# A change to a kernel

A Trainium2 kernel in Tile for eight cores. Each change is traced through the code before it is run; then its result is given, and at the end why.

## The inputs

From the reference program:

~~~python
kernel_name = 'mk_conv_seq_d2_conv_nchw64_06bdce'
~~~

The reference program's inputs, by name, type and shape, before any split over the cores:

~~~text
x: bfloat16 [16, 64, 64, 64]
L0_conv_wq: bfloat16 [64, 64, 1, 1]
L0_conv_q_gamma: bfloat16 [64]
L0_conv_q_beta: bfloat16 [64]
L0_conv_q_mean: bfloat16 [64]
L0_conv_q_var: bfloat16 [64]
L0_conv_wk: bfloat16 [64, 64, 3, 3]
L0_conv_k_gamma: bfloat16 [64]
L0_conv_k_beta: bfloat16 [64]
L0_conv_k_mean: bfloat16 [64]
L0_conv_k_var: bfloat16 [64]
L0_conv_wv: bfloat16 [64, 64, 1, 1]
L0_conv_v_gamma: bfloat16 [64]
L0_conv_v_beta: bfloat16 [64]
L0_conv_v_mean: bfloat16 [64]
L0_conv_v_var: bfloat16 [64]
L0_conv_pos_h: bfloat16 [64, 3, 1]
L0_conv_pos_w: bfloat16 [64, 1, 3]
L0_conv_o_gamma: bfloat16 [64]
L0_conv_o_beta: bfloat16 [64]
L0_conv_o_mean: bfloat16 [64]
L0_conv_o_var: bfloat16 [64]
L1_conv_Wg: bfloat16 [32, 64]
L1_conv_bg: bfloat16 [32]
L1_conv_Wt: bfloat16 [32, 64]
L1_conv_bt: bfloat16 [32]
L1_conv_Wp: bfloat16 [32, 64]
L1_conv_bp: bfloat16 [32]
L1_conv_Ww: bfloat16 [64, 32]
L1_conv_bw: bfloat16 [64]
~~~

## The kernel

This version passes the check below.

~~~python
import ml_dtypes
import numpy as np
import concourse.bass as bass
import concourse.tile as tile
from concourse import mybir
BF = mybir.dt.bfloat16
F32 = mybir.dt.float32
I32 = mybir.dt.int32
ACT = mybir.ActivationFunctionType
ALU = mybir.AluOpType
AX = mybir.AxisListType
EPS = 1e-5
BOUND = 60.0
def input_shard_spec():
    return {"x": (("core_a", "core_b", "hbm"), None, None, None)}
POOL_EARLY = (2, 5)
POOL_LATE = (2, 5, 8, 7, 4)
def _consts():
    ident = np.eye(128, dtype=np.float32)
    p = np.arange(128)
    ih = np.arange(16)
    m16 = ((p[:, None] // 64 == ih[None, :] // 8) & ((p[:, None] % 64) // 8 == ih[None, :] % 8)).astype(np.float32)
    sab = np.zeros((128, 2, 32), np.float32)
    sab[:, 0, :16] = m16
    sab[:, 1, 16:] = m16
    dsel = np.zeros((128, 2), np.float32)
    dsel[32, 0] = 1.0
    dsel[96, 1] = 1.0
    blk = np.zeros((128, 2), np.float32)
    blk[:64, 0] = 1.0
    blk[64:, 1] = 1.0
    ones = np.zeros((128, 128), np.float32)
    ones[0] = 1.0
    return np.concatenate([ident, -ident, sab.reshape(128, 64), dsel, blk, ones], axis=1)
def kernel(tc, ins, outs):
    nc = tc.nc
    out = outs[0]
    g = {k.replace("L0_conv_", "").replace("L1_conv_", ""): v for k, v in ins.items()}
    cst_np = _consts()
    NCST = cst_np.shape[1]
    cst_d = nc.inline_tensor(cst_np.astype(ml_dtypes.bfloat16), name="consts")
    with (
        tc.sbuf_pool(name="cst", bufs=1) as cp,
        tc.sbuf_pool(name="big", bufs=1) as bp,
        tc.sbuf_pool(name="work", bufs=2) as wp,
        tc.sbuf_pool(name="pp", bufs=4) as ppool,
        tc.tile_pool(name="dr", bufs=1, space=bass.MemoryType.DRAM) as dp,
        nc.allow_low_precision(reason="bf16 attention weights"),
    ):
        xd = [bp.tile([128, 64, 64], BF, name=f"xd{i}") for i in range(2)]
        cst = cp.tile([128, NCST], BF, name="cst")
        wk_n = cp.tile([64, 64, 9], BF, name="wk_n")
        wqv_n = cp.tile([64, 2, 64], BF, name="wqv_n")
        par = cp.tile([32, 128], BF, name="par")
        wl = cp.tile([96, 64], BF, name="wl")
        wwn = cp.tile([64, 128], BF, name="wwn")
        prx = cp.tile([32, 128], BF, name="prx")
        warm = cp.tile([1, 8], F32, name="warm")
        nc.vector.memset(par[:], 0.0)
        nc.vector.memset(prx[:], 0.0)
        nc.vector.memset(wwn[:], 0.0)
        nc.vector.memset(warm[:], 0.0)
        nc.scalar.activation(warm[:], warm[:], ACT.Exp)
        names = [n + s for n in "kqvo" for s in ("_var", "_gamma", "_beta", "_mean")]
        def pload(eng, dst, r, src, rep, n):
            eng.dma_start(
                out=dst[r : r + 1, :].rearrange("p (r c) -> p r c", r=rep)[:, :, 0:n],
                in_=src.unsqueeze(0).unsqueeze(0).broadcast_to([1, rep, n]),
            )
        def xload(eng, i, lo, r0, r1):
            s = g["x"][i]
            if lo == 0:
                eng.dma_start(out=xd[i][0:64, r0:r1, :], in_=s[:, r0:r1, :])
            else:
                r1 = min(r1, 63)
                eng.dma_start(out=xd[i][64:128, r0:r1, :], in_=s[:, r0 + 1 : r1 + 1, :])
        nc.sync.dma_start(out=wk_n[:], in_=g["wk"].rearrange("o i a b -> o i (a b)"))
        nc.scalar.dma_start(out=cst[:], in_=cst_d[:, :])
        for i in range(2):
            for lo in range(2):
                xload(nc.sync if lo else nc.scalar, i, lo, 0, 16)
        for k, nm in enumerate(("wq", "wv")):
            (nc.sync if k else nc.scalar).dma_start(out=wqv_n[:, k, :], in_=g[nm].rearrange("o i a b -> o (i a b)"))
        for r, nm in enumerate(names):
            pload(nc.gpsimd if r >= 8 else (nc.sync if r % 2 else nc.scalar), par, r, g[nm][:], 2, 64)
        for k, nm in enumerate(("pos_h", "pos_w")):
            for r in range(2):
                nc.gpsimd.dma_start(out=prx[3 * k : 3 + 3 * k, 64 * r : 64 * r + 64], in_=g[nm].rearrange("c a b -> (a b) c"))
        pload(nc.gpsimd, prx, 6, g["bt"][:], 4, 32)
        pload(nc.gpsimd, prx, 7, g["bw"][:], 2, 64)
        pload(nc.gpsimd, prx, 8, g["bg"][:], 2, 32)
        for i in range(2):
            for lo in range(2):
                xload(nc.sync, i, lo, 16, 32)
        for k, nm in enumerate(("Wt", "Wp", "Wg")):
            nc.sync.dma_start(out=wl[32 * k : 32 * k + 32, :], in_=g[nm][:, :])
        nc.sync.dma_start(out=wwn[:, 0:32], in_=g["Ww"][:, :])
        for i in range(2):
            for lo in range(2):
                xload(nc.sync, i, lo, 32, 64)
        ident = cst[:, 0:128]
        nident = cst[:, 128:256]
        sab = cst[:, 256:320].rearrange("p (a k) -> p a k", a=2)
        dsel = cst[:, 320:322]
        blk = cst[:, 322:324]
        ones = cst[0:1, 324:452]
        wc = cp.tile([128, 8, 64], BF, name="wc")
        wsc = cp.tile([64, 11, 64], BF, name="wsc")
        nc.vector.memset(wc[64:128, 3:8, :], 0.0)
        for i in range(2):
            nc.vector.memset(xd[i][64:128, 63, :], 0.0)
        kE = bp.tile([128, 66, 66], BF, name="kE")
        vE = bp.tile([128, 66, 66], BF, name="vE")
        vO = bp.tile([128, 66, 64], BF, name="vO")
        for t in (kE, vE):
            nc.vector.memset(t[:, 0, :], 0.0)
            nc.vector.memset(t[:, 65, :], 0.0)
            nc.vector.memset(t[:, 1:65, 0:1], 0.0)
            nc.vector.memset(t[:, 1:65, 65:66], 0.0)
        nc.vector.memset(vO[:, 0, :], 0.0)
        nc.vector.memset(vO[:, 65, :], 0.0)
        q = [bp.tile([128, 512], BF, name=f"q{c}") for c in range(8)]
        xm = [bp.tile([128, 512], BF, name=f"xm{c}") for c in range(8)]
        tha = bp.tile([128, 4096], BF, name="tha")
        fia = bp.tile([128, 4096], BF, name="fia")
        gta = bp.tile([128, 32, 2, 64], BF, name="gta")
        ysl = bp.tile([128, 4096], BF, name="ysl")
        wpr = cp.tile([128, 4, 128], BF, name="wpr")
        nc.vector.memset(wpr[:], 0.0)
        nc.vector.memset(gta[:, :, :, 32:64], 0.0)
        nc.vector.memset(gta[:, :, :, 32:33], 1.0)
        th = [tha[:, 512 * c : 512 * c + 512] for c in range(8)]
        fi = [fia[:, 512 * c : 512 * c + 512] for c in range(8)]
        gt = [gta[:, 4 * c : 4 * c + 4] for c in range(8)]
        with tc.psum_pool(name="ps", bufs=1) as psp:
            cnt = {"l0": 0, "f1": 0, "f2": 0, "acc": 0}
            st = {}
            def bank(b, shape, dtype, name):
                return psp.tile(shape, dtype, name=name, tag=f"{name}_{b}", offset=2048 * b)
            def l0t(shape, dtype, name):
                cnt["l0"] += 1
                return bank(cnt["l0"] % 2, shape, dtype, name)
            def mm2(o, w, rhs, start, stop):
                for h in range(2):
                    s = slice(64 * h, 64 * h + 64)
                    nc.tensor.matmul(o[s], w[:, s], rhs, start=start, stop=stop, skip_group_check=True)
            order = [(1, 0), (2, 0), (1, 1), (2, 1), (1, 2), (2, 2), (0, 0), (0, 1), (0, 2)]
            for n, (a, b) in enumerate(order):
                nc.vector.tensor_copy(wsc[:, n, :], wk_n[:, :, 3 * a + b])
            wtp = l0t([128, 8, 64], BF, "wtp")
            for k in range(3):
                nc.tensor.transpose(wtp[:, k, :], wsc[:, 2 * k : 2 * k + 2].rearrange("p a b -> p (a b)"), ident[:64, :64])
            for k in range(3):
                nc.tensor.transpose(wtp[0:64, 3 + k, :], wsc[:, 6 + k, :], ident[:64, :64])
            for k in range(2):
                nc.tensor.transpose(wtp[0:64, 6 + k, :], wqv_n[:, k, :], ident[:64, :64])
            nc.vector.tensor_copy(wc[:, 0:3, :], wtp[:, 0:3, :])
            nc.vector.tensor_copy(wc[0:64, 3:8, :], wtp[0:64, 3:8, :])
            prm = cp.tile([128, 16], F32, name="prm")
            prm2 = cp.tile([128, 32], F32, name="prm2")
            pv4 = prm[:].rearrange("p (n s) -> p n s", s=4)
            inv = cp.tile([128, 4], F32, name="inv")
            bia = cp.tile([128, 4], F32, name="bia")
            half = cp.tile([128, 4], F32, name="half")
            nc.vector.memset(half[:], -0.5)
            def bnw():
                prm_ps = bank(5, [128, 32], BF, "prm_ps")
                nc.tensor.transpose(prm_ps[:], par[:], ident[:32, :32])
                nc.vector.tensor_scalar(inv[:], prm_ps[:, 0:16].rearrange("p (n s) -> p n s", s=4)[:, :, 0], EPS, None, ALU.add)
                nc.vector.tensor_copy(prm[:], prm_ps[:, 0:16])
                nc.gpsimd.tensor_tensor(inv[:], inv[:], half[:], ALU.pow)
                nc.vector.tensor_tensor(inv[:], inv[:], pv4[:, :, 1], ALU.mult)
                nc.vector.tensor_tensor(bia[:], inv[:], pv4[:, :, 3], ALU.mult)
                nc.vector.tensor_tensor(bia[:], pv4[:, :, 2], bia[:], ALU.subtract)
            def bnw2():
                nc.vector.tensor_tensor(inv[:, 2:3], inv[:, 2:3], inv[:, 3:4], ALU.mult)
                nc.vector.tensor_tensor(bia[:, 2:3], bia[:, 2:3], inv[:, 3:4], ALU.mult)
            pos = cp.tile([128, 3, 3], F32, name="pos")
            pos9 = pos[:].rearrange("p a b -> p (a b)")
            def posw():
                px_ps = bank(6, [128, 32], BF, "px_ps")
                nc.tensor.transpose(px_ps[:], prx[:], ident[:32, :32])
                nc.vector.tensor_copy(prm2[:], px_ps[:])
                nc.vector.tensor_tensor(pos[:], prm2[:, 0:3].unsqueeze(2).broadcast_to([128, 3, 3]), prm2[:, 3:6].unsqueeze(1).broadcast_to([128, 3, 3]), ALU.add)
            bth = cp.tile([128, 1], F32, name="bth")
            bwv = cp.tile([128, 1], F32, name="bwv")
            bgc = cp.tile([128, 1], BF, name="bgc")
            wld = cp.tile([96, 2, 64], BF, name="wld")
            wtT, wpT, wgT, wwT = (wpr[:, k, :] for k in range(4))
            def projw():
                nc.vector.tensor_scalar(bth[:], prm2[:, 6:7], 0.5, None, ALU.mult)
                nc.vector.tensor_copy(wld[:], wl[:].unsqueeze(1).broadcast_to([96, 2, 64]))
                nc.vector.tensor_copy(wwn[:, 64:96], wwn[:, 0:32])
                tp = bank(7, [128, 8, 64], BF, "tp")
                tpf = tp[:].rearrange("p a b -> p (a b)")
                nc.tensor.transpose(tpf[:, 0:96], wld[:].rearrange("p r c -> p (r c)"), ident[:96, :96])
                nc.tensor.transpose(tpf[:, 128:192], wwn[:], ident[:64, :64])
                for i in range(2):
                    sl = slice(64 * i, 64 * i + 64)
                    for k in range(2):
                        nc.vector.tensor_scalar(
                            wpr[sl, k, sl].rearrange("p (r d) -> p r d", r=2),
                            tpf[sl, 32 * k : 32 * k + 32].unsqueeze(1).broadcast_to([64, 2, 32]),
                            0.5 if k == 0 else 1.0, None, ALU.mult,
                        )
                    nc.vector.tensor_copy(wpr[sl, 2, 32 * i : 32 * i + 32], tpf[sl, 64:96])
                    nc.vector.tensor_copy(wpr[sl, 3, sl], tpf[sl, 128:192])
                nc.vector.tensor_copy(bgc[:], prm2[:, 8:9])
                bps = bank(6, [128, 1], F32, "bps")
                nc.tensor.matmul(bps[:], wwT, bgc[:], start=True, stop=True)
                nc.vector.tensor_tensor(bwv[:], bps[:], prm2[:, 7:8], ALU.add)
            def convk(c, part):
                r0 = 8 * c
                if part == 0:
                    st["kp"] = l0t([128, 8, 64], F32, "kp")
                kp = st["kp"]
                taps = [(1, 1), (1, 0), (1, 2), (0, 0), (0, 1), (0, 2)]
                for n, (a, b) in list(enumerate(taps))[3 * part : 3 + 3 * part]:
                    widx = b if a == 1 else 3 + b
                    lo = r0 if a == 1 else r0 - 1
                    o0 = max(0, -lo)
                    c0, c1 = (1, 64) if b == 0 else ((0, 63) if b == 2 else (0, 64))
                    for i in range(2):
                        nc.tensor.matmul(
                            kp[64 * i : 64 * i + 64, o0:8, c0:c1], wc[:, widx, :], xd[i][:, lo + o0 : lo + 8, c0 + b - 1 : c1 + b - 1],
                            start=(n == 0), stop=(n == 5), skip_group_check=True,
                        )
            def convk_ev(c, act):
                r0 = 8 * c
                o = kE[:, r0 + 1 : r0 + 9, 1:65]
                if act:
                    nc.scalar.activation(o, st["kp"][:], ACT.Identity, bias=bia[:, 0:1], scale=inv[:, 0:1])
                else:
                    nc.vector.tensor_scalar(o, st["kp"][:], inv[:, 0:1], bia[:, 0:1], ALU.mult, ALU.add)
            def conv1(c, widx, name):
                t = l0t([128, 8, 64], F32, name)
                for i in range(2):
                    nc.tensor.matmul(t[64 * i : 64 * i + 64], wc[:, widx, :], xd[i][:, 8 * c : 8 * c + 8, :], start=True, stop=True, skip_group_check=True)
                return t
            def convq(c):
                qp = conv1(c, 6, "qp")
                nc.scalar.activation(q[c][:].rearrange("p (h w) -> p h w", w=64), qp[:], ACT.Relu, bias=bia[:, 1:2], scale=inv[:, 1:2])
            def convv(c, act):
                r0 = 8 * c
                vp = conv1(c, 7, "vp")
                vd = vE[:, r0 + 1 : r0 + 9, 1:65]
                if act:
                    nc.scalar.activation(vd, vp[:], ACT.Identity, bias=bia[:, 2:3], scale=inv[:, 2:3])
                else:
                    nc.vector.tensor_scalar(vd, vp[:], inv[:, 2:3], bia[:, 2:3], ALU.mult, ALU.add)
                nc.gpsimd.tensor_copy(vO[:, r0 + 1 : r0 + 9, :], vE[:, r0 + 1 : r0 + 9, 1:65])
            def kpos(c):
                r0 = 8 * c
                st["qk", c] = kq = wp.tile([128, 9, 8, 64], BF, name="kq")
                for t in range(9):
                    dy, dx = divmod(t, 3)
                    nc.vector.tensor_scalar(kq[:, t], kE[:, r0 + dy : r0 + dy + 8, dx : dx + 64], 0.0, pos9[:, t : t + 1], ALU.max, ALU.add)
            def qkp(c):
                kq = st["qk", c][:].rearrange("p t h w -> p t (h w)")
                nc.vector.tensor_tensor(kq, kq, q[c][:].unsqueeze(1).broadcast_to([128, 9, 512]), ALU.mult)
            def logits(c):
                kq = st["qk", c]
                lA = l0t([128, 5, 64], F32, "lA")
                lB = l0t([128, 5, 64], F32, "lB")
                for o, t0, t1 in ((lA, 0, 5), (lB, 5, 9)):
                    for b in range(2):
                        for r in range(4):
                            nc.tensor.matmul(
                                o[32 * r : 32 * r + 32, 0 : t1 - t0, :], sab[:, b, :], kq[:, t0:t1, 2 * r + b, :],
                                start=(b == 0), stop=(b == 1), skip_group_check=True, tile_position=(0, 32 * r),
                            )
                st["lg", c] = lA, lB
                mx = wp.tile([128, 2, 64], F32, name="mx")
                nm = wp.tile([128, 64], BF, name="nm")
                nc.vector.tensor_reduce(mx[:, 0, :], lA[:].rearrange("p t n -> p n t"), AX.X, ALU.max)
                nc.vector.tensor_reduce(mx[:, 1, :], lB[:, 0:4].rearrange("p t n -> p n t"), AX.X, ALU.max)
                nc.vector.tensor_tensor(nm[:], mx[:, 0, :], mx[:, 1, :], ALU.max)
                st["nm", c] = nm
            def submax(c):
                lA, lB = st["lg", c]
                nm = st["nm", c]
                for o, n in ((lA, 5), (lB, 4)):
                    mm2(o[:, 0:n], nident, nm[:].unsqueeze(1).broadcast_to([128, n, 64]), False, True)
                P = wp.tile([128, 9, 64], BF, name="P")
                nc.scalar.activation(P[:, 0:5, :], lA[:], ACT.Exp)
                nc.scalar.activation(P[:, 5:9, :], lB[:, 0:4], ACT.Exp)
                st["P", c] = P
            def dens(c):
                P = st["P", c]
                den = st["lg", c][1][:, 4, :]
                for t in range(9):
                    mm2(den, ident, P[:, t, :], t == 0, t == 8)
                rd = wp.tile([128, 64], BF, name="rd")
                nc.vector.reciprocal(rd[:], den)
                nc.vector.tensor_tensor(P[:], P[:], rd[:].unsqueeze(1).broadcast_to([128, 9, 64]), ALU.mult)
                pd = dp.tile([128, 576], BF, name=f"pd{c}")
                nc.sync.dma_start(out=pd[:], in_=P[:].rearrange("p t n -> p (t n)"))
                st["ab", c] = ab = wp.tile([128, 8, 9, 64], BF, name="ab")
                abf = ab[:].rearrange("(g k) s t n -> k g s (t n)", k=8)
                for k in range(8):
                    (nc.gpsimd if c < 1 and k % 2 else nc.sync).dma_start(out=abf[k], in_=pd[:].rearrange("(s g) f -> g s f", g=16))
            def vwin(E, r0, dx, dy0, ndy):
                src, c0 = (vO, 0) if dx == 1 else (vE, dx)
                v = src[:, r0 + dy0 : r0 + dy0 + 8, c0 : c0 + 64]
                rs = v.ap[1][0]
                return bass.AP(v.tensor, v.offset, [list(v.ap[0]), [rs, ndy], [rs, 8], [1, 64]])
            def abv(c, dx, d0, nd):
                a = st["ab", c][:].rearrange("p s (a b) n -> p b a s n", b=3)
                return a[:, dx, d0 : d0 + nd]
            def ptaps(c):
                return POOL_EARLY if c < 2 else POOL_LATE
            def pvp(c):
                pt = ptaps(c)
                for t in pt:
                    dy, dx = divmod(t, 3)
                    w = abv(c, dx, dy, 1)
                    nc.gpsimd.tensor_tensor(w, vwin(None, 8 * c, dx, dy, 1), w, ALU.mult)
                ab = st["ab", c]
                for n, t in enumerate(pt[2:]):
                    o = pt[n % 2]
                    nc.gpsimd.tensor_tensor(ab[:, :, o, :], ab[:, :, o, :], ab[:, :, t, :], ALU.add)
            def pvd(c, dx):
                dys = [dy for dy in range(3) if dy * 3 + dx not in ptaps(c)]
                if not dys:
                    return
                w = abv(c, dx, dys[0], len(dys))
                nc.vector.tensor_tensor(w, vwin(None, 8 * c, dx, dys[0], len(dys)), w, ALU.mult)
            def sig(c, part):
                sord = [t for t in (0, 3, 6, 1, 4, 7, 2, 5, 8) if t not in ptaps(c)] + list(ptaps(c)[:2])
                h = len(sord) // 2
                if part == 0:
                    st["sm"] = l0t([128, 8, 64], F32, "sm")
                for n, t in list(enumerate(sord))[0 if part == 0 else h : h if part == 0 else len(sord)]:
                    mm2(st["sm"], ident, st["ab", c][:, :, t, :], n == 0, n == len(sord) - 1)
            def xout(c):
                xo = xm[c][:].rearrange("p (h w) -> p h w", w=64)
                if c < 2:
                    nc.scalar.activation(xo, st["sm"][:], ACT.Relu, bias=bia[:, 3:4])
                else:
                    nc.vector.tensor_scalar(xo, st["sm"][:], bia[:, 3:4], 0.0, ALU.add, ALU.max)
            def pth(c):
                tps = l0t([128, 512], F32, "tps")
                mm2(tps, wtT, xm[c][:], True, True)
                if c < 2:
                    nc.scalar.activation(th[c], tps[:], ACT.Identity, bias=bth[:])
                else:
                    nc.vector.tensor_scalar(th[c], tps[:], bth[:], None, ALU.add)
            def pfi(c):
                fps = l0t([128, 512], F32, "fps")
                mm2(fps, wpT, xm[c][:], True, True)
                nc.vector.tensor_copy(fi[c], fps[:])
            def pgt(c):
                gp = l0t([128, 4, 2, 32], F32, "gp")
                for m in range(4):
                    mm2(gp[:, m].rearrange("p a b -> p (a b)"), xm[c][:, 128 * m : 128 * m + 128], wgT[:, 0:64], True, True)
                nc.vector.tensor_copy(gt[c][:, :, :, 0:32], gp[:])
            acc = {}
            pend = []
            def qk1(o, j, mt, i):
                s = slice(64 * i, 64 * i + 64)
                nc.tensor.matmul(o, fia[s, 128 * mt : 128 * mt + 128], th[j][s, :], start=True, stop=True)
            def av(u):
                j, mt, ps = u
                for i in range(2):
                    nc.tensor.matmul(
                        acc[j][64 * i : 64 * i + 64, :], gta[:, mt, i, :], ps[i],
                        start=(mt == 0), stop=(mt == 31), skip_group_check=True,
                    )
            def unit(j, mt, wide):
                if j not in acc:
                    acc[j] = bank(2 + (j if j < 3 else (j + 1) % 2), [128, 512], F32, "acc")
                if wide:
                    cnt["f2"] += 1
                    ft = bank(4 + 2 * (cnt["f2"] % 2), [128, 2, 512], F32, "fw")
                    pt = ppool.tile([128, 2, 512], BF, tag="p2", name="pw")
                    for i in range(2):
                        qk1(ft[:, i], j, mt, i)
                    nc.scalar.activation(pt[:], ft[:], ACT.Exp)
                    ps = [pt[:, 0], pt[:, 1]]
                else:
                    fts = []
                    for i in range(2):
                        cnt["f1"] += 1
                        fts.append(bank(5 + cnt["f1"] % 3, [128, 512], F32, "ft"))
                        qk1(fts[i][:], j, mt, i)
                    ps = []
                    for i in range(2):
                        pt = ppool.tile([128, 512], BF, tag=f"p1{i}", name="pt")
                        nc.scalar.activation(pt[:], fts[i][:], ACT.Exp)
                        ps.append(pt[:])
                pend.append((j, mt, ps))
                if len(pend) > 2:
                    av(pend.pop(0))
            def flush():
                while pend:
                    av(pend.pop(0))
            flg = {}
            def guard_sq(c):
                for k, t in enumerate((th, fi)):
                    s = bp.tile([128, 512], BF, name=f"sq{k}_{c}")
                    nc.gpsimd.tensor_tensor(s[:], t[c], t[c], ALU.mult)
                    flg[k, c] = s
            def guard1():
                flg["n"] = nrm = l0t([128, 2, 32, 2], F32, "nrm")
                for c in range(8):
                    for k in range(2):
                        for m in range(4):
                            nc.tensor.matmul(nrm[:, k, 4 * c + m, :], flg[k, c][:, 128 * m : 128 * m + 128], blk, start=True, stop=True)
                flg["x"] = mx4 = cp.tile([128, 2, 2], BF, name="mx4")
                nc.vector.tensor_reduce(mx4[:], nrm[:].rearrange("p k m i -> p k i m"), AX.X, ALU.max)
            def guard2():
                mx4 = flg["x"]
                row = l0t([1, 4, 128], F32, "row")
                for k in range(4):
                    nc.tensor.matmul(row[:, k, :], mx4[:].rearrange("p a b -> p (a b)")[:, k : k + 1], ident, start=True, stop=True)
                r4 = cp.tile([1, 4], F32, name="r4")
                r2 = cp.tile([1, 2], F32, name="r2")
                r1 = cp.tile([1, 1], F32, name="r1")
                flg["b"] = fb = cp.tile([1, 1], BF, name="fb")
                flg["i"] = fli = cp.tile([1, 1], I32, name="fli")
                nc.vector.tensor_reduce(r4[:], row[:], AX.X, ALU.max)
                nc.vector.tensor_tensor(r2[:], r4[:, 0:2], r4[:, 2:4], ALU.mult)
                nc.vector.tensor_scalar(r2[:], r2[:], BOUND * BOUND, None, ALU.is_le)
                nc.vector.tensor_tensor(r1[:], r2[:, 0:1], r2[:, 1:2], ALU.mult)
                nc.vector.tensor_scalar(fli[:], r1[:], -1.0, 1.0, ALU.mult, ALU.add)
                nc.vector.tensor_scalar(fb[:], r1[:], -1.0, 1.0, ALU.mult, ALU.add)
            def guard3():
                bc = l0t([128, 1], F32, "bc")
                nc.tensor.matmul(bc[:], ones, flg["b"][:], start=True, stop=True)
                flg["m"] = msk = cp.tile([128, 1], I32, name="msk")
                nc.vector.tensor_copy(msk[:], bc[:])
                flg["r"] = nc.values_load(flg["i"][0:1, 0:1], min_val=0, max_val=1)
            def slow():
                fs = [bank(b, [128, 512], F32, f"sf{b}") for b in range(2)]
                mxs = cp.tile([128, 2, 4], F32, name="mxs")
                mxa = cp.tile([128, 2, 4], F32, name="mxa")
                mxr = cp.tile([128, 2, 4], BF, name="mxr")
                ngr = cp.tile([1, 512], BF, name="ngr")
                psl = cp.tile([128, 512], BF, name="psl")
                thj = cp.tile([128, 512], BF, name="thj")
                fch = cp.tile([128, 512], BF, name="fch")
                gch = cp.tile([128, 4, 2, 64], BF, name="gch")
                yac = cp.tile([128, 512], F32, name="yac")
                gflat = gta[:].rearrange("p m i d -> p (m i d)")
                with tc.If(flg["r"] > 0):
                    with tc.For_i(0, 8) as j:
                        nc.vector.tensor_copy(thj[:], tha[:, bass.ds(j * 512, 512)])
                        nc.vector.memset(mxa[:], -3.0e38)
                        nc.vector.memset(yac[:], 0.0)
                        with tc.For_i(0, 8) as c:
                            nc.vector.tensor_copy(fch[:], fia[:, bass.ds(c * 512, 512)])
                            for i in range(2):
                                s = slice(64 * i, 64 * i + 64)
                                for nb in range(4):
                                    f = fs[nb % 2]
                                    nc.tensor.matmul(f[:], thj[s, 128 * nb : 128 * nb + 128], fch[s, :], start=True, stop=True)
                                    nc.vector.tensor_reduce(mxs[:, i, nb : nb + 1], f[:], AX.X, ALU.max)
                            nc.vector.tensor_tensor(mxa[:], mxa[:], mxs[:], ALU.max)
                        nc.vector.tensor_copy(mxr[:], mxa[:])
                        with tc.For_i(0, 8) as c:
                            nc.vector.tensor_copy(fch[:], fia[:, bass.ds(c * 512, 512)])
                            nc.vector.tensor_copy(gch[:].rearrange("p m i d -> p (m i d)"), gflat[:, bass.ds(c * 512, 512)])
                            for i in range(2):
                                s = slice(64 * i, 64 * i + 64)
                                for nb in range(4):
                                    nc.tensor.matmul(fs[0][0:1, 128 * nb : 128 * nb + 128], mxr[:, i, nb : nb + 1], nident, start=True, stop=True)
                                nc.vector.tensor_copy(ngr[:], fs[0][0:1, :])
                                for m in range(4):
                                    nc.tensor.matmul(fs[0][:], fch[s, 128 * m : 128 * m + 128], thj[s, :], start=True, stop=False)
                                    nc.tensor.matmul(fs[0][:], ones, ngr[:], start=False, stop=True)
                                    nc.scalar.activation(psl[:], fs[0][:], ACT.Exp)
                                    nc.tensor.matmul(fs[1][s, :], gch[:, m, i, :], psl[:], start=(m == 0), stop=(m == 3), skip_group_check=True)
                            nc.vector.tensor_tensor(yac[:], yac[:], fs[1][:], ALU.add)
                        nc.vector.tensor_copy(ysl[:, bass.ds(j * 512, 512)], yac[:])
            def epi_pieces(j):
                s_ = {}
                def e1():
                    s_["Y"] = bp.tile([128, 512], BF, name=f"Y{j}")
                    nc.vector.tensor_copy(s_["Y"][:], acc[j][:])
                def e2():
                    Y = s_["Y"]
                    nc.vector.copy_predicated(Y[:], flg["m"][:].broadcast_to([128, 512]), ysl[:, 512 * j : 512 * j + 512])
                    dps = l0t([128, 4, 2], F32, "dps")
                    wps = l0t([128, 4, 128], F32, "wps")
                    for m in range(4):
                        nc.tensor.matmul(dps[:, m, :], Y[:, 128 * m : 128 * m + 128], dsel, start=True, stop=True)
                        nc.tensor.matmul(wps[:, m, :], Y[:, 128 * m : 128 * m + 128], wwT, start=True, stop=True)
                    rec = wp.tile([128, 4, 2], F32, name="rec")
                    nc.vector.reciprocal(rec[:], dps[:])
                    s_["yT"] = yT = wp.tile([128, 4, 2, 64], BF, name="yT")
                    nc.vector.tensor_tensor(yT[:], wps[:].rearrange("p m (i o) -> p m i o", i=2), rec[:].unsqueeze(3).broadcast_to([128, 4, 2, 64]), ALU.mult)
                def e3():
                    yT = s_["yT"]
                    fin = l0t([128, 512], F32, "fin")
                    nc.tensor.matmul(fin[:], ident, xm[j][:], start=True, stop=False)
                    for m in range(4):
                        nc.tensor.matmul(fin[:, 128 * m : 128 * m + 128], yT[:, m].rearrange("p i o -> p (i o)"), ident, start=False, stop=(m == 3))
                    yo = wp.tile([128, 512], BF, name="yo")
                    nc.vector.tensor_scalar(yo[:], fin[:], bwv[:, 0:1], None, ALU.add)
                    every = wp.tile([128, 8, 512], BF, name="every")
                    with tc.collective(replica_groups=[list(range(8))], shared_outs=[every[:]], sems=1) as cc:
                        (recv,) = cc.sems
                        cc.remote_dma_broadcast_einops(every[:], yo[:], remote_sem=recv, repeat="R p f -> S p R f")
                        cc.wait_inc(recv, 16, acquire=[every[:]])
                    nc.sync.dma_start(
                        out=out.rearrange("(r i) c h w -> (i c) r (h w)", i=2)[:, :, 512 * j : 512 * j + 512], in_=every[:]
                    )
                return [e1, e2, e3]
            E = mybir.EngineType
            with tc.manual_schedule(engines={E.PE, E.Activation, E.DVE, E.Pool}):
                queue = []
                def u():
                    if queue:
                        j, mt = queue.pop(0)
                        unit(j, mt, False)
                convk(0, 0)
                convk(0, 1)
                kp0 = st["kp"]
                convk(1, 0)
                kp1 = st["kp"]
                convk(1, 1)
                bnw()
                st["kp"] = kp0
                convk_ev(0, True)
                st["kp"] = kp1
                convk_ev(1, False)
                bnw2()
                posw()
                kpos(0)
                convq(0)
                convv(0, True)
                qkp(0)
                convq(1)
                convv(1, True)
                convk(2, 0)
                convk(2, 1)
                convk_ev(2, True)
                logits(0)
                submax(0)
                dens(0)
                kpos(1)
                convq(2)
                convv(2, True)
                projw()
                qkp(1)
                for n in range(0, 8):
                    cv, lo, pv = n + 3, n + 1, n
                    hc, hl, hp = (0 <= z < 8 for z in (cv, lo, pv))
                    early = cv <= 4
                    u()
                    if n > 1:
                        pvp(pv)
                    if hl and lo > 1:
                        kpos(lo)
                    if hc:
                        convk(cv, 0)
                        convk(cv, 1)
                        convk_ev(cv, early)
                    u()
                    if hc:
                        convq(cv)
                    u()
                    if hl and lo > 1:
                        qkp(lo)
                    if hc:
                        convv(cv, early)
                    u()
                    if n <= 1:
                        pvp(pv)
                    u()
                    if hl:
                        logits(lo)
                    if n > 1:
                        pvd(pv, 0)
                    u()
                    if hl:
                        submax(lo)
                    if n > 1:
                        pvd(pv, 1)
                        pvd(pv, 2)
                    u()
                    if hl:
                        dens(lo)
                    if n <= 1:
                        for dx in range(3):
                            pvd(pv, dx)
                    u()
                    if hp:
                        sig(pv, 0)
                    u()
                    if hp:
                        sig(pv, 1)
                        xout(pv)
                    u()
                    if hp:
                        pth(pv)
                    u()
                    if hp:
                        pfi(pv)
                    u()
                    if hp:
                        pgt(pv)
                    u()
                    if hp:
                        js = range(min(pv, 2) + 1)
                        for j in js:
                            for c in ([pv] if j < pv or pv > 2 else range(pv + 1)):
                                queue += [(j, 4 * c + m) for m in range(4)]
                while queue:
                    u()
                flush()
                eps = [epi_pieces(j) for j in range(3)]
                for e in (eps[2], eps[0], eps[1]):
                    e.pop(0)()
                nc.gpsimd.memset(ysl[:], 0.0)
                for c in range(8):
                    guard_sq(c)
                todo = []
                step = 0
                for j in range(3, 8):
                    for mt in range(32):
                        unit(j, mt, True)
                        step += 1
                        if step in (26, 30, 34):
                            (guard1, guard2, guard3)[(step - 26) // 4]()
                        if step == 44:
                            slow()
                            todo = eps[0] + eps[1] + eps[2] + todo
                        if step >= 44 and step % 2 and todo:
                            todo.pop(0)()
                    if j < 7:
                        ep = epi_pieces(j)
                        if step < 44:
                            ep.pop(0)()
                        todo += ep
                flush()
                for e in epi_pieces(7):
                    todo.append(e)
                while todo:
                    todo.pop(0)()
~~~

## The check

Each version is built for the chip and then run in the instruction-level simulator with its race detector on. The run must end, and the outputs must be finite and agree with the reference within bounds. A version can fail by a data race, a semaphore race, a deadlock, NaN or inf, wrong values, a read of memory that it has not written, or a refusal by the build. The simulator fills memory that was never written with NaN and refuses most reads of bytes that still belong to an earlier tile. Tile gives a tile its slot at its first write; tiles of one tag take their slots in the order in which the code first writes them, while other ready work may be reordered; a deadlock over slots is found when the kernel is built.

## Change 1, to the kernel above

~~~diff
--- before.py
+++ after.py
@@ -348,7 +348,10 @@
             def pfi(c):
                 fps = l0t([128, 512], F32, "fps")
                 mm2(fps, wpT, xm[c][:], True, True)
-                nc.vector.tensor_copy(fi[c], fps[:])
+                if c < 1:
+                    nc.scalar.activation(fi[c], fps[:], ACT.Copy)
+                else:
+                    nc.vector.tensor_copy(fi[c], fps[:])
             def pgt(c):
                 gp = l0t([128, 4, 2, 32], F32, "gp")
                 for m in range(4):
@@ -532,65 +535,50 @@
                 qkp(0)
                 convq(1)
                 convv(1, True)
-                convk(2, 0)
-                convk(2, 1)
-                convk_ev(2, True)
-                logits(0)
-                submax(0)
-                dens(0)
-                kpos(1)
-                convq(2)
-                convv(2, True)
-                projw()
-                qkp(1)
-                for n in range(0, 8):
-                    cv, lo, pv = n + 3, n + 1, n
-                    hc, hl, hp = (0 <= z < 8 for z in (cv, lo, pv))
+                for n in range(-1, 8):
+                    cv, lo, pv, kq = n + 3, n + 1, n, n + 2
+                    hc, hl, hp, hk = (0 <= z < 8 for z in (cv, lo, pv, kq))
                     early = cv <= 4
                     u()
-                    if n > 1:
+                    if hp:
                         pvp(pv)
-                    if hl and lo > 1:
-                        kpos(lo)
-                    if hc:
+                    if n == -1:
                         convk(cv, 0)
                         convk(cv, 1)
                         convk_ev(cv, early)
+                    if hl:
+                        logits(lo)
+                    u()
+                    if hc and n >= 0:
+                        convk(cv, 0)
+                        convk(cv, 1)
+                        convk_ev(cv, early)
+                    u()
+                    if hl:
+                        submax(lo)
                     u()
                     if hc:
                         convq(cv)
                     u()
-                    if hl and lo > 1:
-                        qkp(lo)
+                    if hl:
+                        dens(lo)
+                    if hp:
+                        for dx in range(3):
+                            pvd(pv, dx)
+                    u()
                     if hc:
                         convv(cv, early)
                     u()
-                    if n <= 1:
-                        pvp(pv)
-                    u()
-                    if hl:
-                        logits(lo)
-                    if n > 1:
-                        pvd(pv, 0)
-                    u()
-                    if hl:
-                        submax(lo)
-                    if n > 1:
-                        pvd(pv, 1)
-                        pvd(pv, 2)
-                    u()
-                    if hl:
-                        dens(lo)
-                    if n <= 1:
-                        for dx in range(3):
-                            pvd(pv, dx)
-                    u()
+                    if n == 0:
+                        kpos(kq)
                     if hp:
                         sig(pv, 0)
                     u()
                     if hp:
                         sig(pv, 1)
                         xout(pv)
+                    if hk and n != 0:
+                        kpos(kq)
                     u()
                     if hp:
                         pth(pv)
@@ -600,6 +588,10 @@
                     u()
                     if hp:
                         pgt(pv)
+                    if hk:
+                        qkp(kq)
+                    if n == -1:
+                        projw()
                     u()
                     if hp:
                         js = range(min(pv, 2) + 1)
~~~

### Trace

1. The hunks, in diff order.
 - `pfi`: for `c < 1` the copy from `fps` to `fi[0]` moves from VectorE to ScalarE, as `ACT.Copy`. It touches an l0 bank and `fia` columns 0 to 511.
 - Prologue: `convk(2)`, `convk_ev(2)`, `logits(0)`, `submax(0)`, `dens(0)`, `kpos(1)`, `convq(2)`, `convv(2)`, `projw` and `qkp(1)` are removed. The loop starts at n = -1, with `kq = n + 2`.
 - Loop top: `pvp(pv)` runs for every pv >= 0. At n = -1 the order is `convk(2)`, then `logits(0)`. For n >= 0 it is `logits(lo)`, `convk(cv, ...)`, `submax(lo)`.
 - Middle: `convq(cv)`, then `dens(lo)`, the three `pvd`, `convv(cv)`. These use l0 banks 0 and 1, with tags such as `kp_0`, `qp_1`, `lA_1`.
 - Tail: `kpos(kq)` around `sig` and `xout`, `qkp(kq)` after `pgt`, `projw()` at n = -1 (banks 6 and 7).

2. `pfi` on ScalarE. ScalarE may read fp32 PSUM and write bf16 SBUF. Scale and bias keep their defaults. The source is written by `mm2(fps, wpT, xm[c][:], True, True)` just before, and Tile places the wait. The first reader of `fia` is `qk1`, queued after `pgt(0)`. Nothing is wrong here.

3. Producers for the moved calls at n = -1.
 - `logits(0)` reads kq(0), complete after `qkp(0)` ahead of the loop.
 - `kpos(1)` reads kE rows 8 to 17. Row 17 comes from `convk_ev(2)`, earlier in the same trip. `pos9` comes from `posw()` before the loop.
 - `qkp(1)` needs `q[1]`, written by `convq(1)` before the loop.
 - `projw()` reads `prm2`, `wl` and `wwn`, all loaded earlier. Its results are first used by `pth(0)` at n = 0.
 - `bank(7...)` and `bank(6...)` are idle, because `queue` is still empty and `u()` does nothing.
 Every read has its writer ahead of it.

4. Producers in a later trip. At n = 0, `kpos(2)` reads kE rows 16 to 25, and row 25 comes from `convk_ev(3)` earlier in that trip. `pvp(0)` and `pvd(0, dx)` read `ab` from `dens(0)` of the previous trip, and vE/vO rows 0 to 9, where row 9 is from `convv(1)`. At n = 7, `hl`, `hc` and `hk` are false, so only the attention tail runs. Tag `kq` has two slots: kq(2) reuses kq(0)'s slot after `logits(0)`, a trip earlier. The SBUF side closes.

5. PSUM bank counting, from `cnt["l0"] += 1` and `cnt["l0"] % 2`.
 - `wtp` = 1, bank 1.
 - kp(0) = 2, bank 0; kp(1) = 3, bank 1.
 - qp(0) = 4, bank 0; vp(0) = 5, bank 1; qp(1) = 6, bank 0; vp(1) = 7, bank 1.
 - Loop n = -1: kp(2) = 8, bank 0. `logits(0)`: lA = 9, bank 1; lB = 10, bank 0. qp(2) = 11, bank 1. vp(2) = 12, bank 0.

6. Does n = -1 clash? lB takes bank 0 after `convk_ev(2)` has read kp(2). qp(2) takes bank 1, where lA lies. lA's last access is `nc.scalar.activation(P[:, 0:5, :], lA[:], ACT.Exp)` in `submax(0)`, which precedes `convq(2)`. lB stays in bank 0 through `dens(0)`, where `den = st["lg", c][1][:, 4, :]`, and vp(2) asks for bank 0 only afterwards. This trip is sound.

7. Trip n = 0. `logits(1)`: lA = 13, bank 1; lB = 14, bank 0. Next comes `convk(3, 0)`, since `hc and n >= 0` holds: kp = 15, bank 1. Bank 1 still holds lA(1). lA has accesses left: `mm2(o[:, 0:n], nident, ...)`, which adds the negated maximum, and the Exp. Both are in `submax(1)`, which the new code places after `convk(3)`.

8. Can something let kp(3) have bank 1 earlier? Its tag `kp_1` differs from `lA_1`, but both carry `offset=2048 * b`, so both are the same 2 KiB bank. The first write of kp(3) must wait for the release of lA(1), which depends on all of lA(1)'s accessors, including the `submax(1)` matmuls. Those are TensorE instructions, and kp(3)'s first matmul is also on TensorE.

9. Could the order on TensorE be changed to rescue it? The block is `tc.manual_schedule(engines={E.PE, E.Activation, E.DVE, E.Pool})`, so PE keeps the written order: `convk(3)` matmuls, then `submax(1)` matmuls. The Trainium skill's TensorE page has MATMULs start and complete in program order, with only weight loads pulled ahead, so the chip does not swap them either. The wait is circular: kp(3) waits on lA(1)'s release, and that release waits on matmuls queued behind kp(3).

10. Did the old loop have the same pattern? There, between `logits(lo)` and `dens(lo)`, only `pvd` and `u()` stood. `u()` uses banks 5 to 7 and the `acc` banks from 2 up, so no l0 tile was requested while lA and lB lived. The removed order is what kept the banks free.

11. Middle trip, n = 3. sm, tps, fps and gp add four allocations a trip beside lA, lB, kp, qp and vp, so the parity shifts. kp is still the second allocation after lA, so it always shares lA's bank. Trips n = 0 to 4 (cv <= 7) all repeat the cycle. In `sig`, no l0 tile falls between part 0 and part 1, so that part closes.

12. Weighing. The riskless pieces are the ScalarE copy, the SBUF producers and the n = -1 trip. The cycle at n = 0 depends on no timing and involves one engine's fixed order, so it should be found while the kernel is scheduled, before any value is computed. If bank ownership were not enforced, kp(3) would overwrite the logits and give wrong values, but the slot rule makes the circular wait come first. The forecast is a deadlock over PSUM bank 1 between kp(3) and lA(1).

Verdict before the run: it deadlocks (chance of passing: 3 in 100).

### Result

The version deadlocked.

~~~text
concourse.bass_interp.DeadlockException: Deadlock detected!
Tile kp_454 (needed by I-455, InstMatmult from kernel.py::224) is waiting for a slot of tag 'kp_1' of pool 'ps' (bufs=1); live tiles on the bytes of that tag's free slots: lA_431.
If tiles on the same bytes must be live at the same time, give one of them other bytes, for example with offset= or a larger ring window.
Core 0, ins I-456, InstMatmult from kernel.py::224 deadlocked waiting for instruction I-455, InstMatmult from kernel.py::224 to start in instruction I-456
Core 0, ins I-457, InstMatmult from kernel.py::224 deadlocked waiting for instruction I-456, InstMatmult from kernel.py::224 to start in instruction I-457
Core 0, ins I-459, InstMatmult from kernel.py::224 deadlocked waiting for instruction I-458, InstMatmult from kernels/tile_own_2
~~~

## Trying a fix

Step 7 found this. Tile kp_454, needed by I-455 from line 224, is its kp(3) and live lA_431 is its lA(1); tag kp_1 names bank 1. I-456 and I-457 only queue behind I-455. Moving convk before logits in every trip gives lA's next turn to qp, after submax.

~~~diff
--- before.py
+++ after.py
@@ -543,5 +543,5 @@
                     if hp:
                         pvp(pv)
-                    if n == -1:
+                    if hc:
                         convk(cv, 0)
                         convk(cv, 1)
@@ -550,8 +550,4 @@
                         logits(lo)
                     u()
-                    if hc and n >= 0:
-                        convk(cv, 0)
-                        convk(cv, 1)
-                        convk_ev(cv, early)
                     u()
                     if hl:
~~~

Each trip with convolutions now takes kp, lA, lB, qp, vp. lB follows kp's evacuation, qp follows submax's Exp on lA, and vp follows dens on lB, so either parity closes. kE rows still precede kpos, and kq and ab keep two slots. Allocation totals do not change. The remaining risk is a second fault in the moved pvp, kpos or projw calls that the deadlock hid; none shows in the recount. Chance of passing: 91 in 100.

The patched version passed the check.

The check passes, so the deadlock is gone; the patched version was not run on a chip. The patch cures the fault by allocation order. It gives up one part of the change: for n = 0 to 4 `convk` no longer stands between `logits` and `submax`. The single pass does not prove the ScalarE copy or any other hunk alone.

## Why change 1 failed

The first write of a tile on an l0 bank waits for the last use of the tile before it on that bank. It can never run if one of those uses is held behind that write, by engine order or through a chain of waits. In trip n = 0 the first write of kp(3) waits for lA(1), and the matmuls of `submax(1)` on lA(1) are queued behind it on PE. The circle comes from `cnt["l0"] % 2`, `offset=2048 * b` and the written order that `tc.manual_schedule` keeps on PE. Before the change, `submax` and `dens` followed `logits` with no l0 request between.

A second circle lay behind the first (not run). In the failing version's trip n = 0, `convq(3)` takes qp = 16, bank 0, while lB(1) = 14 is needed there until `dens(1)`, written later. The patch removes it too. The trip now counts kp = 13, lA = 14, lB = 15 and qp = 16, so qp shares bank 0 with lA, whose last reader is in `submax(1)`. vp = 17 takes lB's bank 1 after `dens(1)`.

On a chip. The build stops while the instructions are being ordered, so no program exists and nothing reaches a chip.

The trace in hindsight. Steps 5 and 7 to 9 decided it, and they hold: counts 13, 14 and 15 recount correctly.

Step 10 is false in its words "only `pvd` and `u()` stood": `submax(lo)` stood there too, though it requests no l0 tile, so its conclusion holds.

An omission: the n = 0 walk ends at kp(3), one allocation before qp(3) meets lB(1). Step 6 cleared qp for n = -1 alone, where qp = 11 is in bank 1 with lA. That trip wrote `convk` ahead of `logits`, and the patched version gives every trip that has convolutions the same order.

The result bears out step 9's reliance on PE keeping the written order.

To carry over. When calls that allocate from a rotating PSUM bank pair are reordered under a manual schedule, number every allocation for each distinct trip, and check that no access to a tile is held, by engine order or through a chain of waits, behind the first write of the next tile on its bank. In straight code, without `tc.If`, `tc.For_i` or `tc.block()`, writing every accessor of the earlier tile ahead of that first write is enough when the tiles of every other tag keep to this too. Continue past the first clash.
